# A change to a kernel

A Trainium2 kernel in raw Bass. Each change is traced through the code before it is run; then its result is given, and at the end why.

## The inputs

From the reference program:

~~~python
kernel_name = 'mk_cond_resid_d1_seqx_r4_12d635'
_drawn_inputs = setup_inputs
def setup_inputs(seed: int=0):
    np.random.seed(seed)
    _w = jnp.asarray
    def _rec_inputs():
        import jax
        import jax.numpy as jnp
        _rk = jax.random.key(seed)
        x = -7.109e-05 + 0.9999 * jax.random.normal(jax.random.fold_in(_rk, 1), (32, 64, 1024), jnp.float32)
        _lenS = 64 - jax.random.randint(jax.random.fold_in(_rk, 7), (32,), 0, max(1, 64 // 4) + 1, jnp.int32)
        _lenS2 = 64 - jax.random.randint(jax.random.fold_in(_rk, 8), (32,), 0, max(1, 64 // 4) + 1, jnp.int32)
        condB_scale = 0.000342416 + 0.0128191 * jax.random.normal(jax.random.fold_in(_rk, 11), (32,), jnp.float32)
        itok_Bx4096x4096_0_255 = jax.random.randint(jax.random.fold_in(_rk, 12), (32, 1024, 1024), 0, 64, jnp.int32)
        condB_wscale = jax.random.uniform(jax.random.fold_in(_rk, 13), (32,), jnp.float32, 0.0, 0.00091742)
        itok_Bx4096_0_255 = jax.random.randint(jax.random.fold_in(_rk, 15), (32, 1024), 0, 64, jnp.int32)
        condB_bscale = jax.random.uniform(jax.random.fold_in(_rk, 16), (32,), jnp.float32, 0.0, 0.000800939)
        return (x, condB_scale, itok_Bx4096x4096_0_255, condB_wscale, itok_Bx4096_0_255, condB_bscale, _lenS)
    x, condB_scale, itok_Bx4096x4096_0_255, condB_wscale, itok_Bx4096_0_255, condB_bscale, _lenS = _rec_inputs()
    def _L0_cond_setup():
        import jax, jax.numpy as jnp
        import numpy as np
        key = jax.random.key(seed)
        ks = jax.random.split(key, 10)
        N, OUT, IN = (8, 1024, 1024)
        B, S = (8, 512)
        return {'x': jax.random.normal(ks[0], (B, S, IN), dtype=jnp.float32), 'weight': jax.random.normal(ks[1], (OUT, IN), dtype=jnp.float32) * 0.02, 'bias': jax.random.normal(ks[2], (OUT,), dtype=jnp.float32) * 0.02, 'scale': jax.random.normal(ks[3], (N,), dtype=jnp.float32) * 0.01, 'wq': jax.random.randint(ks[4], (N, OUT, IN), 0, 64, dtype=jnp.int32), 'wscale': jax.random.uniform(ks[5], (N,), dtype=jnp.float32) * 0.001, 'wzp': jax.random.randint(ks[6], (N,), 0, 64, dtype=jnp.int32), 'bq': jax.random.randint(ks[7], (N, OUT), 0, 64, dtype=jnp.int32), 'bscale': jax.random.uniform(ks[8], (N,), dtype=jnp.float32) * 0.001, 'bzp': jax.random.randint(ks[9], (N,), 0, 64, dtype=jnp.int32)}
    _L0_cond_all = _L0_cond_setup()
    _L0_cond_in = {k: v for k, v in _L0_cond_all.items() if k in ('weight', 'bias')}
    del _L0_cond_all
    return {'x': x, 'condB_scale': condB_scale, 'itok_Bx4096x4096_0_255': itok_Bx4096x4096_0_255, 'condB_wscale': condB_wscale, 'itok_Bx4096_0_255': itok_Bx4096_0_255, 'condB_bscale': condB_bscale, '_lenS': _lenS, 'L0_cond_weight': _L0_cond_in['weight'], 'L0_cond_bias': _L0_cond_in['bias']}
def setup_inputs(seed=0):
    import zlib
    import numpy as np
    out = dict(_drawn_inputs(seed))
    spreads = {}
    factors = {'condB_scale': 38.424,
     'condB_wscale': 200.0,
     'condB_bscale': 200.0,
     'L0_cond_weight': 200.0,
     'L0_cond_bias': 200.0}
    for name, (base, spread) in spreads.items():
        noise = np.random.default_rng([zlib.crc32(name.encode()), seed]).standard_normal(out[name].shape)
        drawn = base * np.exp(spread * noise) if base else spread * noise
        out[name] = jnp.asarray(drawn.astype(out[name].dtype))
    for name, factor in factors.items():
        out[name] = (out[name] * factor).astype(out[name].dtype)
    return out
~~~

## The kernel

This version passes the check below.

~~~python
from contextlib import ExitStack
import concourse.bass as bass
from concourse import mybir
ALU = mybir.AluOpType
ACT = mybir.ActivationFunctionType
AX = mybir.AxisListType
F32 = mybir.dt.float32
I32 = mybir.dt.int32
P = 128
F = 4
G = P // F
R = 4
H = P // 2
V = 6
LATE = 4
BANK = 512
BIG = 4
RING = 5
X_TILE = 4
def cond_linear_residual(nc: bass.Bass, x, scale, wq, wscale, bq, bscale, zp, weight, bias, out):
    N, OUT, IN = wq.shape
    TOK = x.shape[0] * x.shape[1]
    KT = IN // P
    TT = TOK // P
    QT = BANK // P
    Q = TT // QT
    NB = OUT // P
    SLOT = 2 * IN
    NF = N // F
    BLOCKS = OUT // P - V // 2
    TILES = BLOCKS * NF
    COLS = BLOCKS * P
    PAIRS = Q // 2
    assert Q == 4 and N % F == 0 and TT % X_TILE == 0 and NF > RING + 1 and P == R * G and H == 2 * G and V > 3
    x_rows = x.rearrange("b s k -> (b s) k").rearrange("(p t) k -> p t k", t=TT)
    out_rows = out.rearrange("b s o -> (b s) o").rearrange("(p t) o -> p t o", t=TT)
    ctx = ExitStack()
    with ctx:
        def sb(name, shape, dt=F32):
            return ctx.enter_context(nc.sbuf_tensor(name, shape, dt))
        def sem(name):
            return ctx.enter_context(nc.semaphore(name))
        ring = sb("ring", [P, BIG, 2, SLOT], I32)
        xT = sb("xT", [P, KT, TOK])
        wgt = sb("wgt", [P, IN])
        folded = sb("folded", [P, 2, BANK])
        WT = sb("WT", [P, KT * P])
        yT = sb("yT", [P, BANK])
        y = sb("y", [P, TT, OUT])
        ident = sb("ident", [P, P])
        fold = sb("fold", [P, G])
        group = sb("group", [P, F])
        coef_f = sb("coef_f", [P, NF])
        zp_sum = sb("zp_sum", [P, 1])
        b_cols = sb("b_cols", [P, 3])
        b_coef = sb("b_coef", [P, F])
        b_col = sb("b_col", [P, BLOCKS + V])
        acc = ctx.enter_context(nc.psum_tensor("acc", [P, Q, BANK], F32))
        turn = ctx.enter_context(nc.psum_tensor("turn", [P, 4, BANK], F32))
        tile_loaded = [sem(f"tile_loaded{s}") for s in range(BIG)]
        small_loaded = [sem(f"small_loaded{s}") for s in range(RING)]
        x_loaded = [sem(f"x_loaded{i}") for i in range(TT // X_TILE)]
        wgt_loaded = sem("wgt_loaded")
        stage_loaded = sem("stage_loaded")
        coefs_loaded = sem("coefs_loaded")
        bias_loaded = sem("bias_loaded")
        bscale_loaded = sem("bscale_loaded")
        zeroed = sem("zeroed")
        picked = sem("picked")
        ident_ready = sem("ident_ready")
        resid_in_wgt = sem("resid_in_wgt")
        stage_zeroed = sem("stage_zeroed")
        resid_added = sem("resid_added")
        setup = sem("setup")
        row_ready = sem("row_ready")
        coef_spread = sem("coef_spread")
        coef_ready = sem("coef_ready")
        b_rows_ready = sem("b_rows_ready")
        b_done = sem("b_done")
        b_taken = sem("b_taken")
        x_turned = sem("x_turned")
        xT_ready = sem("xT_ready")
        summed = sem("summed")
        wgt_read = sem("wgt_read")
        w_added = sem("w_added")
        w_folded = sem("w_folded")
        w_turned = sem("w_turned")
        last_multiplied = sem("last_multiplied")
        half_folded = sem("half_folded")
        half_ready = sem("half_ready")
        WT_ready = sem("WT_ready")
        bank_done = sem("bank_done")
        yT_ready = sem("yT_ready")
        y_turned = sem("y_turned")
        banks_free = sem("banks_free")
        stored = sem("stored")
        block = ctx.enter_context(nc.Block())
        BC = OUT // F
        b_rows = folded[:, 0, 0:BC]
        bq_rows = folded[:, 0, BC:2 * BC].bitcast(I32)
        bias_row = WT[0:1, 0:OUT]
        pick = yT[:, 0:P].rearrange("p (a c) -> p a c", a=F)
        def in_row(at, width):
            return yT[0:1, P + at * N:P + at * N + width]
        scale_row, wscale_row, bscale_row = in_row(0, N), in_row(1, N), in_row(2, N)
        zp_row = in_row(3, N).bitcast(I32)
        zp_terms = in_row(4, N)
        coef_row = in_row(5, N + 1)
        b_spread = folded[0:1, 1, 0:3 * N * F].rearrange("p (i n f) -> p i n f", i=3, n=N)
        ones_row = folded[0:1, 1, 3 * N * F:3 * N * F + P]
        coef = acc[:, Q - 1, 0:N + 1]
        b_spread_to = acc[:, Q - 1, 2 * N:2 * N + 3]
        def x_turn(t):
            return turn[:, t % 2 * 2:t % 2 * 2 + 2, :].rearrange("p s f -> p (s f)")
        PART = R * IN // TT
        def big_tile(t):
            return ring[:, t % BIG, :, :].rearrange("p h f -> p (h f)")
        def parted(tile):
            return tile.rearrange("p (t f) -> p t f", f=PART)
        block_W = y[:, :, OUT - PART:OUT]
        def block_W_half(j, h):
            at = (j * IN + h * BANK) // PART
            return y[:, at:at + BANK // PART, OUT - PART:OUT]
        def block_WT():
            return WT[:, :].rearrange("k (j o) -> k j o", o=P)
        def banks_of(n):
            return n * Q
        def halves_of(n):
            return n * 2
        BANKS = banks_of(BLOCKS)
        HALVES = halves_of(BLOCKS)
        first_free = TILES % BIG
        small_places = [(first_free, 0), ((first_free + 1) % BIG, 0), ((first_free + 1) % BIG, 1),
                        ((first_free + 2) % BIG, 0), ((first_free + 2) % BIG, 1)]
        stage = ring[:, first_free, 1, :].bitcast(F32)
        def W(v):
            return ring[:, (first_free + 3) % BIG, v % 2, :].bitcast(F32)
        last_product = W(V)
        def half_of(pairs, s):
            return pairs.rearrange("p (r k) -> p r k", r=2)[:, :, s * (IN // 2):(s + 1) * (IN // 2)]
        def small_tile(s):
            place, half = small_places[s % RING]
            return ring[:, place, half, :]
        def unit_WT(v):
            return (WT if v % 2 else wgt)[:, 0:KT * H].rearrange("k (j o) -> k j o", o=H)
        def unit_yT(b):
            return wgt[:, KT * H:KT * H + BANK] if b else yT[:, :]
        def y_bank(v, b):
            at = COLS + v * H
            return y[:, 2 * b * QT:2 * (b + 1) * QT, at:at + H].rearrange("p (h t) o -> p t h o", h=2)
        def bank(v, b):
            return v % 2 * PAIRS + b
        def as_bank(v, b):
            return acc[:, bank(v, b), :].rearrange("p (t h o) -> p t h o", h=2, o=H)
        def last_bank(q):
            return (bank(V - 1, 0) + q) % Q
        def last_yT(q):
            return unit_yT(q % 2)[:, 0:BANK // 2]
        def last_turned(q):
            return acc[:, last_bank(q), 0:BANK // 2].rearrange("p (t h o) -> p t h o", h=2, o=H)
        def last_y(q):
            return y[:, q * QT:(q + 1) * QT, OUT - H:OUT].rearrange("p (h t) o -> p t h o", h=2)
        def last_added(s):
            return turn[:, (V - 1 + s) % 2, 0:BANK // 2]
        def last_folded(s):
            return folded[:, 0, s * BANK // 2:(s + 1) * BANK // 2]
        def last_w_turned(s):
            return turn[:, 2 + (V - 1 + s) % 2, 0:BANK // 2].rearrange("k (j r c) -> k j r c", r=2, c=G)
        def last_WT(s):
            return unit_WT(V - 1)[:, s * KT // 2:(s + 1) * KT // 2, :].rearrange("k j (c r) -> k j r c", r=2)
        def unit_rows(v):
            return slice(COLS + v * H, COLS + (v + 1) * H)
        @block.sync
        def _(sp):
            for i in range(TT // X_TILE):
                sp.dma_start(y[:, i * X_TILE:(i + 1) * X_TILE, :], x_rows[:, i * X_TILE:(i + 1) * X_TILE, :]
                             ).then_inc(x_loaded[i], 16)
            for t in range(TILES):
                n, i = t // NF, t % NF
                if t >= BIG:
                    sp.wait_ge(summed, t - BIG + 1)
                sp.dma_start(big_tile(t),
                             wq[i:N:NF, n * P:(n + 1) * P, :].rearrange("a (c r) k -> c a (r k)", r=R)
                             ).then_inc(tile_loaded[t % BIG], 16)
                if n and i == BIG - 1:
                    sp.wait_ge(wgt_read, n)
                    sp.dma_start(wgt[:, :], weight[n * P:(n + 1) * P, :]).then_inc(wgt_loaded, 16)
            def load_stage(v):
                sp.dma_start(stage[0:P:F, :], weight[unit_rows(v), :].rearrange("(c r) k -> c (r k)", r=2)
                             ).then_inc(stage_loaded, 16)
            for s in range(V * NF):
                v, i = s // NF, s % NF
                sp.wait_ge(summed, TILES + s - RING + 1 if s >= RING else TILES - BIG + 1 + (s + 1) // 2)
                sp.dma_start(small_tile(s), wq[i:N:NF, unit_rows(v), :].rearrange("a (c r) k -> c a (r k)", r=2)
                             ).then_inc(small_loaded[s % RING], 16)
                if s == 0:
                    sp.wait_ge(stage_zeroed, 1)
                    load_stage(0)
                if i == RING and v + 1 < V:
                    sp.wait_ge(summed, TILES + v * NF + 1)
                    load_stage(v + 1)
            sp.wait_ge(banks_free, BANKS + (V - 2) * PAIRS)
            sp.dma_start(out_rows[:, :, 0:OUT - P], y[:, :, 0:OUT - P]).then_inc(stored, 16)
            for q in range(Q):
                sp.wait_ge(banks_free, BANKS + (V - 1) * PAIRS + q + 1)
                sp.dma_start(out_rows[:, q * QT:(q + 1) * QT, OUT - P:],
                             y[:, q * QT:(q + 1) * QT, OUT - P:]).then_inc(stored, 16)
            sp.wait_ge(stored, 16 * (1 + Q))
        @block.gpsimd
        def _(pool):
            nc.gpsimd.memset(ident[:, :], 0.0).then_inc(zeroed, 1)
            nc.gpsimd.memset(pick, 0.0).then_inc(zeroed, 1)
            nc.gpsimd.memset(ones_row[:, :], 1.0).then_inc(row_ready, 1)
            pool.wait_ge(zeroed, 2)
            nc.gpsimd.affine_select(out=ident[:, :], in_=ident[:, :], compare_op=ALU.not_equal, fill=1.0,
                                    base=0, pattern=[[-1, P]], channel_multiplier=1).then_inc(ident_ready, 1)
            for a in range(F):
                nc.gpsimd.affine_select(out=pick[:, a, :], in_=pick[:, a, :], compare_op=ALU.not_equal, fill=1.0,
                                        base=-a, pattern=[[-F, G]], channel_multiplier=1).then_inc(picked, 1)
            pool.wait_ge(ident_ready, 1)
            for n in range(BLOCKS):
                pool.wait_ge(wgt_loaded, 16 * (n + 1))
                diag = wgt[:, n * P:(n + 1) * P]
                nc.gpsimd.tensor_tensor(diag, diag, ident[:, :], ALU.add).then_inc(resid_in_wgt, 1)
            pool.wait_ge(summed, TILES - BIG + 1)
            nc.gpsimd.memset(stage[:, :], 0.0).then_inc(stage_zeroed, 1)
            for v in range(V):
                pool.wait_ge(stage_loaded, 16 * (v + 1))
                for r in range(2):
                    at = r * IN + COLS + v * H + r
                    diag = stage[:, at:at + H - 1:2]
                    nc.gpsimd.tensor_tensor(diag, diag, ident[:, 0:P:F], ALU.add).then_inc(resid_added, 1)
        @block.vector
        def _(dve):
            dve.wait_ge(picked, F)
            nc.vector.reduce_sum(fold[:, :], pick.rearrange("p a c -> p c a"), axis=AX.X).then_inc(setup, 1)
            nc.vector.reduce_sum(group[:, :], pick, axis=AX.X).then_inc(setup, 1)
            dve.wait_ge(coefs_loaded, 3 * 16)
            nc.vector.tensor_tensor(coef_row[:, 0:N], scale_row[:, :], wscale_row[:, :], ALU.mult).then_inc(row_ready, 1)
            nc.vector.tensor_tensor(zp_terms[:, :], scale_row[:, :], zp_row[:, :], ALU.mult).then_inc(setup, 1)
            dve.wait_ge(setup, 3)
            nc.vector.reduce_sum(coef_row[:, N:N + 1], zp_terms[:, :], axis=AX.X).then_inc(row_ready, 1)
            dve.wait_ge(bscale_loaded, 16)
            for i, row in enumerate((scale_row, bscale_row, zp_row)):
                nc.vector.tensor_copy(b_spread[:, i, :, :],
                                      row[:, :].rearrange("p (n f) -> p n f", f=1).to_broadcast([1, N, F])
                                      ).then_inc(row_ready, 1)
            dve.wait_ge(coef_spread, 1)
            nc.vector.tensor_scalar(coef_f[:, :], coef[:, 0:NF], group[:, 0:1], None, ALU.mult).then_inc(coef_ready, 1)
            nc.vector.tensor_copy(zp_sum[:, :], coef[:, N:N + 1]).then_inc(setup, 1)
            for a in range(1, F):
                dve.wait_ge(coef_ready, a)
                nc.vector.scalar_tensor_tensor(
                    out=coef_f[:, :], in0=coef[:, a * NF:(a + 1) * NF], scalar=group[:, a:a + 1], in1=coef_f[:, :],
                    op0=ALU.mult, op1=ALU.add).then_inc(coef_ready, 1)
            dve.wait_ge(coef_ready, F)
            dve.wait_ge(setup, 4)
            def bias_rows():
                nc.vector.tensor_copy(b_cols[:, :], b_spread_to).then_inc(setup, 1)
                dve.wait_ge(setup, 5)
                nc.vector.tensor_scalar(b_coef[:, :], group[:, :], b_cols[:, 0:1], None, ALU.mult).then_inc(b_rows_ready, 1)
                dve.wait_ge(bias_loaded, 2 * 16)
                nc.vector.tensor_scalar(b_rows, bq_rows, b_cols[:, 1:2], b_cols[:, 2:3],
                                        ALU.mult, ALU.add).then_inc(b_rows_ready, 1)
            for t in range(TILES):
                n, i = t // NF, t % NF
                if t == BIG - 1:
                    bias_rows()
                if i == 0:
                    if n:
                        dve.wait_ge(w_added, halves_of(n))
                    else:
                        dve.wait_ge(x_turned, TT)
                    dve.wait_ge(tile_loaded[t % BIG], 16 * (t // BIG + 1))
                    nc.vector.tensor_scalar(block_W, parted(big_tile(t)), coef_f[:, 0:1], None,
                                            ALU.mult).then_inc(summed, 1)
                else:
                    dve.wait_ge(tile_loaded[t % BIG], 16 * (t // BIG + 1))
                    dve.wait_ge(summed, t)
                    nc.vector.scalar_tensor_tensor(out=block_W, in0=parted(big_tile(t)), scalar=coef_f[:, i:i + 1],
                                                   in1=block_W, op0=ALU.mult, op1=ALU.add).then_inc(summed, 1)
            for s in range(V * NF - 1):
                v, i = s // NF, s % NF
                part = W(v)
                if i == 0:
                    dve.wait_ge(resid_added, 2 * (v + 1))
                    if v >= 2:
                        dve.wait_ge(w_added, HALVES + v - 1)
                    else:
                        dve.wait_ge(summed, TILES)
                dve.wait_ge(small_loaded[s % RING], 16 * (s // RING + 1))
                if i:
                    dve.wait_ge(summed, TILES + s)
                nc.vector.scalar_tensor_tensor(
                    out=part, in0=small_tile(s), scalar=coef_f[:, i:i + 1],
                    in1=part if i else stage[:, :], op0=ALU.mult, op1=ALU.add).then_inc(summed, 1)
            s = V * NF - 1
            dve.wait_ge(w_added, HALVES + V - 1)
            dve.wait_ge(small_loaded[s % RING], 16 * (s // RING + 1))
            for h in range(2):
                nc.vector.tensor_scalar(half_of(last_product, h), half_of(small_tile(s), h),
                                        coef_f[:, NF - 1:NF], None, ALU.mult).then_inc(last_multiplied, 1)
            dve.wait_ge(w_added, HALVES + V + 1)
            nc.vector.tensor_scalar(last_folded(1), last_added(1), zp_sum[:, 0:1], None, ALU.add).then_inc(half_folded, 1)
            dve.wait_ge(w_turned, HALVES + V + 1)
            nc.vector.tensor_copy(last_WT(1), last_w_turned(1)).then_inc(half_ready, 1)
            for q in range(Q):
                dve.wait_ge(y_turned, BANKS + (V - 1) * PAIRS + q + 1)
                nc.vector.tensor_copy(last_y(q), last_turned(q)).then_inc(banks_free, 1)
        @block.tensor
        def _(pe):
            pe.wait_ge(ident_ready, 1)
            for t in range(TT):
                if t == X_TILE:
                    pe.wait_ge(row_ready, 6)
                    for i in range(3):
                        nc.tensor.matmul(b_spread_to[:, i:i + 1], b_spread[:, i, :, :].rearrange("p n f -> p (n f)"),
                                         ones_row[:, 0:1], start=True, stop=True)
                    nc.tensor.matmul(coef, ones_row[:, :], coef_row[:, :], start=True, stop=True).then_inc(coef_spread, 1)
                if t % X_TILE == 0:
                    pe.wait_ge(x_loaded[t // X_TILE], 16)
                if t >= 2:
                    pe.wait_ge(xT_ready, t - 1)
                for k in range(KT):
                    mm = nc.tensor.transpose(x_turn(t)[:, k * P:(k + 1) * P],
                                             y[:, t, k * P:(k + 1) * P], ident[:, :])
                mm.then_inc(x_turned, 1)
            pe.wait_ge(b_rows_ready, 2)
            def bias_of(to, first):
                rows = to.shape[0]
                f, at = first // BC, first % BC
                nc.tensor.matmul(to, b_rows[:, at:at + rows], b_coef[:, f:f + 1], start=True, stop=False)
                return nc.tensor.matmul(to, bias_row[:, first:first + rows], ones_row[:, 0:1], start=False, stop=True)
            for n in range(BLOCKS):
                bias_of(acc[:, 0, n:n + 1], n * P)
            for v in range(V):
                for p0 in range(0, P, H):
                    mm = bias_of(acc[p0:p0 + H, 0, BLOCKS + v:BLOCKS + v + 1], COLS + v * H)
            mm.then_inc(b_done, 1)
            pe.wait_ge(xT_ready, TT)
            pe.wait_ge(setup, 1)
            def add_wgt(n):
                pe.wait_ge(resid_in_wgt, n + 1)
                for h in range(2):
                    if n:
                        pe.wait_ge(w_folded, halves_of(n - 1) + h + 1)
                    for j in range(R):
                        mm = nc.tensor.matmul(turn[j * G:(j + 1) * G, h, :], ident[:, j:P:R],
                                              wgt[:, h * BANK:(h + 1) * BANK], start=True, stop=False)
                mm.then_inc(wgt_read, 1)
            def add_block(n):
                pe.wait_ge(summed, (n + 1) * NF)
                for h in range(2):
                    for j in range(R):
                        mm = nc.tensor.matmul(turn[j * G:(j + 1) * G, h, :], fold[:, :], block_W_half(j, h),
                                              start=False, stop=True)
                    mm.then_inc(w_added, 1)
            def turn_block(n):
                for h in range(2):
                    pe.wait_ge(w_folded, halves_of(n) + h + 1)
                    if n:
                        pe.wait_ge(WT_ready, halves_of(n - 1) + h + 1)
                    for m in range(KT // 2):
                        mm = nc.tensor.transpose(turn[:, 2 + h, m * P:(m + 1) * P], folded[:, h, m * P:(m + 1) * P],
                                                 ident[:, :])
                    mm.then_inc(w_turned, 1)
            def block_back(n, q):
                pe.wait_ge(yT_ready, banks_of(n) + q + 1)
                for t in range(QT):
                    mm = nc.tensor.transpose(acc[:, q, t * P:(t + 1) * P], yT[:, t * P:(t + 1) * P], ident[:, :])
                mm.then_inc(y_turned, 1)
            def keep_warm(n):
                pe.wait_ge(summed, (n + 2) * NF - 1)
                pe.wait_ge(banks_free, banks_of(n) + 1)
                for k in range(4):
                    nc.tensor.matmul(acc[:, 0, :], xT[:, k, 0:P], xT[:, k, 0:BANK], start=True, stop=True)
            def add_w(v):
                pe.wait_ge(summed, TILES + (v + 1) * NF)
                pe.wait_ge(w_folded, HALVES + v - 1)
                for j in range(4):
                    rows = W(v)[:, j % 2 * IN:(j % 2 + 1) * IN].rearrange("p (m h k) -> p h m k", h=2, k=P)
                    mm = nc.tensor.matmul(turn[j * G:(j + 1) * G, v % 2, :], fold[:, :], rows[:, j // 2, :, :],
                                          start=True, stop=True)
                mm.then_inc(w_added, 1)
            def turn_w(v):
                pe.wait_ge(w_folded, HALVES + v + 1)
                pe.wait_ge(WT_ready, HALVES + v - 1)
                for m in range(KT // 2):
                    mm = nc.tensor.transpose(turn[:, 2 + v % 2, m * P:(m + 1) * P], folded[:, 0, m * P:(m + 1) * P],
                                             ident[:, :])
                mm.then_inc(w_turned, 1)
            def turn_back(v, b):
                pe.wait_ge(yT_ready, BANKS + v * PAIRS + b + 1)
                for t in range(QT):
                    mm = nc.tensor.transpose(acc[:, bank(v, b), t * P:(t + 1) * P],
                                             unit_yT(b)[:, t * P:(t + 1) * P], ident[:, :])
                mm.then_inc(y_turned, 1)
            def add_last():
                v = V - 1
                pe.wait_ge(w_folded, HALVES + v)
                pe.wait_ge(summed, TILES + V * NF - 1)
                for s in range(2):
                    add_half(W(v), s, start=True, stop=False)
                for s in range(2):
                    pe.wait_ge(last_multiplied, s + 1)
                    add_half(last_product, s, start=False, stop=True).then_inc(w_added, 1)
            def add_half(of, s, start, stop):
                for j in range(4):
                    rows = of[:, j % 2 * IN:(j % 2 + 1) * IN].rearrange("p (m h k) -> p h m k", h=2, k=P)
                    mm = nc.tensor.matmul(last_added(s)[j * G:(j + 1) * G, :], fold[:, :],
                                          rows[:, j // 2, 2 * s:2 * s + 2, :], start=start, stop=stop)
                return mm
            def turn_last():
                for s in range(2):
                    if s == 0:
                        pe.wait_ge(w_folded, HALVES + V)
                    else:
                        pe.wait_ge(half_folded, 1)
                    for m in range(2):
                        mm = nc.tensor.transpose(turn[:, 2 + (V - 1 + s) % 2, m * P:(m + 1) * P],
                                                 last_folded(s)[:, m * P:(m + 1) * P], ident[:, :])
                    mm.then_inc(w_turned, 1)
            add_wgt(0)
            add_block(0)
            turn_block(0)
            pe.wait_ge(b_taken, 1)
            for n in range(BLOCKS):
                for q in range(Q):
                    if n + 1 == BLOCKS and q == Q - 1:
                        add_w(0)
                    if n:
                        pe.wait_ge(banks_free, banks_of(n - 1) + q + 1)
                    for k in range(KT):
                        if q == 0 and k % (KT // 2) == 0:
                            pe.wait_ge(WT_ready, halves_of(n) + k // (KT // 2) + 1)
                        mm = nc.tensor.matmul(acc[:, q, :], block_WT()[:, k, :], xT[:, k, q * BANK:(q + 1) * BANK],
                                              start=(k == 0), stop=(k == KT - 1))
                    mm.then_inc(bank_done, 1)
                    if q:
                        block_back(n, q - 1)
                if n + 1 < BLOCKS:
                    add_wgt(n + 1)
                    block_back(n, Q - 1)
                    if n + 2 == BLOCKS:
                        keep_warm(n)
                    add_block(n + 1)
                    turn_block(n + 1)
                else:
                    turn_w(0)
                    block_back(n, Q - 1)
            for v in range(V - 1):
                pe.wait_ge(WT_ready, HALVES + v + 1)
                for b in range(PAIRS):
                    pe.wait_ge(banks_free, BANKS + (v - 2) * PAIRS + b + 1)
                    for k in range(KT):
                        if v + 1 < LATE and b and k == KT // 2:
                            add_w(v + 1)
                            turn_back(v, 0)
                        for h in range(2):
                            at = (2 * b + h) * BANK
                            mm = nc.tensor.matmul(acc[h * H:(h + 1) * H, bank(v, b), :], unit_WT(v)[:, k, :],
                                                  xT[:, k, at:at + BANK], start=(k == 0), stop=(k == KT - 1))
                    mm.then_inc(bank_done, 1)
                if v + 1 < LATE:
                    turn_w(v + 1)
                    turn_back(v, 1)
                elif v + 2 < V:
                    add_w(v + 1)
                    turn_back(v, 0)
                    turn_w(v + 1)
                    turn_back(v, 1)
                else:
                    add_last()
                    turn_back(v, 0)
                    turn_last()
                    turn_back(v, 1)
            def back(q):
                pe.wait_ge(yT_ready, BANKS + (V - 1) * PAIRS + q + 1)
                for t in range(QT // 2):
                    mm = nc.tensor.transpose(acc[:, last_bank(q), t * P:(t + 1) * P],
                                             last_yT(q)[:, t * P:(t + 1) * P], ident[:, :])
                mm.then_inc(y_turned, 1)
            pe.wait_ge(WT_ready, HALVES + V)
            for q in range(Q):
                pe.wait_ge(banks_free, BANKS + (V - 3 if q < PAIRS else V - 2) * PAIRS + q % PAIRS + 1)
                for k in range(KT):
                    if q == 0 and k == KT // 2:
                        pe.wait_ge(half_ready, 1)
                    for h in range(2):
                        at = q * BANK + h * (BANK // 2)
                        mm = nc.tensor.matmul(acc[h * H:(h + 1) * H, last_bank(q), 0:BANK // 2],
                                              unit_WT(V - 1)[:, k, :], xT[:, k, at:at + BANK // 2],
                                              start=(k == 0), stop=(k == KT - 1))
                mm.then_inc(bank_done, 1)
                if q:
                    back(q - 1)
            back(Q - 1)
        @block.scalar
        def _(act):
            def row(v):
                return v.rearrange("(a n) -> a n", a=1)
            act.dma_start(scale_row[:, :], row(scale)).then_inc(coefs_loaded, 16)
            act.dma_start(wscale_row[:, :], row(wscale)).then_inc(coefs_loaded, 16)
            act.dma_start(zp_row[:, :], row(zp)).then_inc(coefs_loaded, 16)
            act.dma_start(bscale_row[:, :], row(bscale)).then_inc(bscale_loaded, 16)
            act.dma_start(wgt[:, :], weight[0:P, :]).then_inc(wgt_loaded, 16)
            act.dma_start(bq_rows, bq.rearrange("n (f k) -> (n f) k", f=F)).then_inc(bias_loaded, 16)
            act.dma_start(bias_row, row(bias)).then_inc(bias_loaded, 16)
            for t in range(TT):
                act.wait_ge(x_turned, t + 1)
                nc.scalar.copy(xT[:, :, t * P:(t + 1) * P],
                               x_turn(t).rearrange("k (j p) -> k j p", p=P)).then_inc(xT_ready, 1)
            act.wait_ge(b_done, 1)
            nc.scalar.copy(b_col[:, :], acc[:, 0, 0:BLOCKS + V]).then_inc(b_taken, 1)
            act.wait_ge(b_taken, 1)
            act.wait_ge(setup, 4)
            def take_folded_block(n):
                for h in range(2):
                    act.wait_ge(w_added, halves_of(n) + h + 1)
                    if n:
                        act.wait_ge(w_turned, halves_of(n - 1) + h + 1)
                    nc.scalar.activation(folded[:, h, :], turn[:, h, :], ACT.Identity,
                                         bias=zp_sum[:, 0:1]).then_inc(w_folded, 1)
            def take_block(n):
                for h in range(2):
                    act.wait_ge(w_turned, halves_of(n) + h + 1)
                    nc.scalar.copy(
                        block_WT()[:, h * KT // 2:(h + 1) * KT // 2, :].rearrange("k j (c r) -> k j r c", r=R),
                        turn[:, 2 + h, :].rearrange("k (j r c) -> k j r c", r=R, c=G)).then_inc(WT_ready, 1)
            def take_block_product(n, q):
                act.wait_ge(bank_done, banks_of(n) + q + 1)
                if n or q:
                    act.wait_ge(y_turned, banks_of(n) + q)
                nc.scalar.activation(yT[:, :], acc[:, q, :], ACT.Identity, bias=b_col[:, n:n + 1]).then_inc(yT_ready, 1)
            def take_block_result(n, q):
                act.wait_ge(y_turned, banks_of(n) + q + 1)
                nc.scalar.copy(y[:, q * QT:(q + 1) * QT, n * P:(n + 1) * P],
                               acc[:, q, :].rearrange("p (t o) -> p t o", o=P)).then_inc(banks_free, 1)
            def take_folded(v):
                act.wait_ge(w_added, HALVES + v + 1)
                act.wait_ge(w_turned, HALVES + v)
                nc.scalar.activation(folded[:, 0, :], turn[:, v % 2, :], ACT.Identity,
                                     bias=zp_sum[:, 0:1]).then_inc(w_folded, 1)
            def take_w(v):
                act.wait_ge(w_turned, HALVES + v + 1)
                nc.scalar.copy(unit_WT(v).rearrange("k j (c r) -> k j r c", r=2),
                               turn[:, 2 + v % 2, :].rearrange("k (j r c) -> k j r c", r=2, c=G)).then_inc(WT_ready, 1)
            def take_product(v, b):
                act.wait_ge(bank_done, BANKS + v * PAIRS + b + 1)
                act.wait_ge(y_turned, BANKS + ((v - 1) * PAIRS + b + 1 if v else 0))
                nc.scalar.activation(unit_yT(b), acc[:, bank(v, b), :], ACT.Identity,
                                     bias=b_col[:, BLOCKS + v:BLOCKS + v + 1]).then_inc(yT_ready, 1)
            def take_result(v, b):
                act.wait_ge(y_turned, BANKS + v * PAIRS + b + 1)
                nc.scalar.copy(y_bank(v, b), as_bank(v, b)).then_inc(banks_free, 1)
            take_folded_block(0)
            take_block(0)
            for n in range(BLOCKS):
                take_block_product(n, 0)
                for q in range(1, Q - 1):
                    take_block_product(n, q)
                    take_block_result(n, q - 1)
                if n + 1 == BLOCKS:
                    take_folded(0)
                take_block_product(n, Q - 1)
                if n + 1 == BLOCKS:
                    take_w(0)
                take_block_result(n, Q - 2)
                take_block_result(n, Q - 1)
                if n + 1 < BLOCKS:
                    take_folded_block(n + 1)
                    take_block(n + 1)
            for v in range(V - 1):
                take_product(v, 0)
                if v + 1 < LATE:
                    take_folded(v + 1)
                    take_product(v, 1)
                    take_w(v + 1)
                elif v + 2 < V:
                    take_product(v, 1)
                    take_folded(v + 1)
                    take_w(v + 1)
                else:
                    take_product(v, 1)
                    act.wait_ge(w_added, HALVES + V)
                    act.wait_ge(w_turned, HALVES + V - 1)
                    nc.scalar.activation(last_folded(0), last_added(0), ACT.Identity,
                                         bias=zp_sum[:, 0:1]).then_inc(w_folded, 1)
                    act.wait_ge(w_turned, HALVES + V)
                    nc.scalar.copy(last_WT(0), last_w_turned(0)).then_inc(WT_ready, 1)
                take_result(v, 0)
                take_result(v, 1)
            for q in range(Q):
                act.wait_ge(y_turned, BANKS + ((V - 1) * PAIRS + q - 1 if q >= 2 else (V - 2) * PAIRS + q + 1))
                act.wait_ge(bank_done, BANKS + (V - 1) * PAIRS + q + 1)
                nc.scalar.activation(last_yT(q), acc[:, last_bank(q), 0:BANK // 2], ACT.Identity,
                                     bias=b_col[:, BLOCKS + V - 1:BLOCKS + V]).then_inc(yT_ready, 1)
_INS = ['x', 'condB_scale', 'itok_Bx4096x4096_0_255', 'condB_wscale', 'itok_Bx4096_0_255', 'condB_bscale',
        '_lenS', 'L0_cond_weight', 'L0_cond_bias']
_OUTS = [((32, 64, 1024), 'float32')]
def kernel(**inputs):
    import numpy as _np
    import concourse.bacc as _bacc
    from concourse import mybir as _mybir
    from concourse.bass_utils import run_bass_kernel_spmd as _run
    nc = _bacc.Bacc("TRN2", target_bir_lowering=False, num_devices=1)
    arrays, args = {}, []
    for name in _INS:
        a = _np.ascontiguousarray(inputs[name])
        arrays[f"in_{name}_dram"] = a
        args.append(nc.dram_tensor(f"in_{name}_dram", a.shape, _mybir.dt.from_np(a.dtype), kind="ExternalInput").ap())
    for i, (shape, dtype) in enumerate(_OUTS):
        dt = _mybir.dt.from_np(_np.dtype(dtype))
        args.append(nc.dram_tensor(f"out_{i}_dram", shape, dt, kind="ExternalOutput").ap())
    cond_linear_residual(nc, *args)
    r = _run(nc, [arrays], core_ids=[0])
    got = tuple(r.results[0][f"out_{i}_dram"] for i in range(len(_OUTS)))
    return got[0]
~~~

## The check

Each version is built for the chip and then run in the instruction-level simulator with its race detector on. The run must end, and the outputs must be finite and agree with the reference within bounds. A version can fail by a data race, a semaphore race, a deadlock, NaN or inf, wrong values, a read of memory that it has not written, or a refusal by the build. The simulator fills memory that was never written with NaN and refuses most reads of bytes that still belong to an earlier tile.

## Change 1, to the kernel above

~~~diff
--- before.py
+++ after.py
@@ -11,7 +11,7 @@
 G = P // F
 R = 4
 H = P // 2
-V = 6
+V = 8
 LATE = 4
 BANK = 512
 BIG = 4
@@ -93,6 +93,8 @@
         yT_ready = sem("yT_ready")
         y_turned = sem("y_turned")
         banks_free = sem("banks_free")
+        final_back = sem("final_back")
+        final_taken = sem("final_taken")
         stored = sem("stored")
         block = ctx.enter_context(nc.Block())
         BC = OUT // F
@@ -158,6 +160,12 @@
             return unit_yT(q % 2)[:, 0:BANK // 2]
         def last_turned(q):
             return acc[:, last_bank(q), 0:BANK // 2].rearrange("p (t h o) -> p t h o", h=2, o=H)
+        def final_half(of, s):
+            return of[:, s * P:(s + 1) * P]
+        def final_turned(s):
+            return turn[:, s, 0:P].rearrange("p (h o) -> p h o", h=2)
+        def final_y(s):
+            return y[:, (Q - 1) * QT:, OUT - H:OUT].rearrange("p (h t) o -> p t h o", h=2)[:, s, :, :]
         def last_y(q):
             return y[:, q * QT:(q + 1) * QT, OUT - H:OUT].rearrange("p (h t) o -> p t h o", h=2)
         def last_added(s):
@@ -199,13 +207,24 @@
                 if i == RING and v + 1 < V:
                     sp.wait_ge(summed, TILES + v * NF + 1)
                     load_stage(v + 1)
+            def store(q, start, stop):
+                sp.dma_start(out_rows[:, q * QT:(q + 1) * QT, start:stop],
+                             y[:, q * QT:(q + 1) * QT, start:stop]).then_inc(stored, 16)
             sp.wait_ge(banks_free, BANKS + (V - 2) * PAIRS)
-            sp.dma_start(out_rows[:, :, 0:OUT - P], y[:, :, 0:OUT - P]).then_inc(stored, 16)
-            for q in range(Q):
-                sp.wait_ge(banks_free, BANKS + (V - 1) * PAIRS + q + 1)
-                sp.dma_start(out_rows[:, q * QT:(q + 1) * QT, OUT - P:],
-                             y[:, q * QT:(q + 1) * QT, OUT - P:]).then_inc(stored, 16)
-            sp.wait_ge(stored, 16 * (1 + Q))
+            store(2, 0, OUT - P)
+            store(1, 0, OUT - P)
+            sp.wait_ge(banks_free, BANKS + (V - 1) * PAIRS)
+            store(3, 0, OUT - H)
+            sp.wait_ge(banks_free, BANKS + (V - 1) * PAIRS + 1)
+            store(0, 0, OUT)
+            sp.wait_ge(banks_free, BANKS + (V - 1) * PAIRS + 2)
+            store(1, OUT - P, OUT)
+            sp.wait_ge(banks_free, BANKS + (V - 1) * PAIRS + 3)
+            store(2, OUT - P, OUT)
+            sp.wait_ge(banks_free, BANKS + (V - 1) * PAIRS + 4)
+            sp.wait_ge(final_taken, 1)
+            store(3, OUT - H, OUT)
+            sp.wait_ge(stored, 7 * 16)
         @block.gpsimd
         def _(pool):
             nc.gpsimd.memset(ident[:, :], 0.0).then_inc(zeroed, 1)
@@ -304,9 +323,14 @@
             nc.vector.tensor_scalar(last_folded(1), last_added(1), zp_sum[:, 0:1], None, ALU.add).then_inc(half_folded, 1)
             dve.wait_ge(w_turned, HALVES + V + 1)
             nc.vector.tensor_copy(last_WT(1), last_w_turned(1)).then_inc(half_ready, 1)
-            for q in range(Q):
+            def take_last(q):
                 dve.wait_ge(y_turned, BANKS + (V - 1) * PAIRS + q + 1)
                 nc.vector.tensor_copy(last_y(q), last_turned(q)).then_inc(banks_free, 1)
+            take_last(0)
+            take_last(1)
+            take_last(2)
+            dve.wait_ge(final_back, 1)
+            nc.vector.tensor_copy(final_y(0), final_turned(0)).then_inc(banks_free, 1)
         @block.tensor
         def _(pe):
             pe.wait_ge(ident_ready, 1)
@@ -494,7 +518,11 @@
                 mm.then_inc(bank_done, 1)
                 if q:
                     back(q - 1)
-            back(Q - 1)
+            pe.wait_ge(WT_ready, HALVES + V)
+            pe.wait_ge(half_folded, 1)
+            for s in range(2):
+                pe.wait_ge(yT_ready, BANKS + (V - 1) * PAIRS + Q + s)
+                nc.tensor.transpose(turn[:, s, 0:P], final_half(last_yT(Q - 1), s), ident[:, :]).then_inc(final_back, 1)
         @block.scalar
         def _(act):
             def row(v):
@@ -593,8 +621,12 @@
             for q in range(Q):
                 act.wait_ge(y_turned, BANKS + ((V - 1) * PAIRS + q - 1 if q >= 2 else (V - 2) * PAIRS + q + 1))
                 act.wait_ge(bank_done, BANKS + (V - 1) * PAIRS + q + 1)
-                nc.scalar.activation(last_yT(q), acc[:, last_bank(q), 0:BANK // 2], ACT.Identity,
-                                     bias=b_col[:, BLOCKS + V - 1:BLOCKS + V]).then_inc(yT_ready, 1)
+                for s in range(1 if q + 1 < Q else 2):
+                    part = slice(s * P, (s + 1) * P) if q + 1 == Q else slice(0, BANK // 2)
+                    nc.scalar.activation(last_yT(q)[:, part], acc[:, last_bank(q), part], ACT.Identity,
+                                         bias=b_col[:, BLOCKS + V - 1:BLOCKS + V]).then_inc(yT_ready, 1)
+            act.wait_ge(final_back, 2)
+            nc.scalar.copy(final_y(1), final_turned(1)).then_inc(final_taken, 1)
 _INS = ['x', 'condB_scale', 'itok_Bx4096x4096_0_255', 'condB_wscale', 'itok_Bx4096_0_255', 'condB_bscale',
         '_lenS', 'L0_cond_weight', 'L0_cond_bias']
 _OUTS = [((32, 64, 1024), 'float32')]
~~~

### Trace

1. The diff, hunk by hunk.
 - `V = 8`: changes BLOCKS, TILES, COLS, every unit index and the width of `b_col`.
 - New semaphores `final_back` and `final_taken`.
 - New views `final_half`, `final_turned` (PSUM `turn` banks 0 and 1) and `final_y` (SBUF `y`).
 - The SP tail becomes seven `store` calls, with waits on `banks_free`, `final_taken` and `stored`.
 - The vector tail becomes `take_last` for 0..2, then a copy behind `final_back`.
 - The tensor tail replaces `back(Q - 1)` with two transposes into `turn`.
 - The scalar tail splits the last product in two and adds a copy to `final_y(1)`.

2. Constants. N=32, IN=OUT=1024, TT=16, KT=8, QT=4, Q=4, NF=8, PAIRS=2. With V=8: BLOCKS = 8-4 = 4 (was 5), TILES=32, COLS=512, BANKS=16, HALVES=8. The asserts hold: NF 8 > 6 and V > 3. The blocks cover rows 0..511 and the units cover 512+64v up to 1023, so all outputs are covered.

3. Ring places. `first_free = TILES % BIG` is 32%4=0, and was 40%4=0. Places are (0,0),(1,0),(1,1),(2,0),(2,1), stage is (0,1), and W sits in slot 3. The last small tile is s=63, with 63%5=3 giving place (2,0); its wait is `small_loaded[3]` at 16*(12+1). Tiles s=3,8,...,63 are 13 loads on that semaphore, so the count agrees. W(7) is half 1 and `last_product` W(8) is half 0, which W(6) used; DVE waits `w_added, HALVES + V - 1` = 15, that is add_w(0..6), so W(6) has been read by then.

4. Space. ring, xT and y are 65536 each, 196608; wgt, folded and WT add 12288; yT 2048; ident 512; fold 128; group 16, coef_f 32, zp_sum 4, b_cols 12, b_coef 16, b_col 48. The total is 211712 bytes against about 208 KiB. Growth is 4 bytes. Semaphores number 49, below the 256 on the core, of which some are reserved. It fits.

5. Does `y` collide with `block_W`? PART = 4*1024/16 = 256, so block_W is columns 768..1023. Block results reach column 511 only. Units 4..7 write 768 and up. `take_result(4, 0)` waits for unit 4's `y_turned`, and on the tensor queue that follows `add_block(3)`, whose matmuls complete in program order. Closed.

6. The `elif v + 2 < V` arm used to run for v=3 only and now runs for v=3,4,5. Is a repeat safe? Take v=4.
 - Tensor: `add_w(5)` waits summed 32+48 and w_folded 8+4, so unit 3 has left turn bank 1. `turn_back(4, 0)` waits yT_ready 16+8+1. `turn_w(5)` waits w_folded 14 and WT_ready 12 (units 0..3, so turn bank 3 is free).
 - Scalar: product(4,0), product(4,1), `take_folded(5)` (w_added 14, w_turned 13), `take_w(5)` (w_turned 14), then two results.
 - `take_w(5)` overwrites the WT used by unit 3; product(4,1) has already waited for unit 4's bank_done, and unit 3's matmuls precede it.
 - Neither queue waits on something the other issues later.
 - v=5 then waits banks_free 16+6+b+1, results of unit 3. That was met in the pass of v=3.

7. The `else` arm at v=6. `add_last` waits w_folded 8+7 (units 0..6 folded) and summed 32+63=95; DVE makes 63 unit increments, s=0..62. `last_added(0)` is turn bank 7%2=1 and `last_added(1)` is bank 0, both already folded. WT_ready: 8 block halves, take_w(0..6), then `last_WT(0)`: 16 = HALVES+V. Counts agree.

8. Bias. `b_col` has 12 columns, and unit v reads column 4+v, last 11. `bias_of` splits by BC=256: first=960 gives f=3, at=192, rows 64, ending at 256. In bounds. Each two-matmul group closes before the next `start=True` in the bank, so clearing the bits, which the Trainium skill gives as whole bank × quadrants, hurts no open sum.

9. Scalar's last products. For q=3 the waits come before the inner loop: y_turned 16+14+2 (back(1), the previous reader of `unit_yT(1)`) and bank_done 16+14+4. The two pieces write wgt 512..639 and 640..767, and yT_ready goes to 16+14+4, then +5. The tensor waits `BANKS + (V - 1) * PAIRS + Q + s` are 34 and 35. Base 30, with q=0..2 giving 31..33: they match exactly. The second activation writes while the first transpose reads, but in disjoint columns.

10. Are turn banks 0 and 1 free when the transposes write them? Bank 0 was last read by DVE into `last_folded(1)`; `pe.wait_ge(half_folded, 1)` follows that. Bank 1 was last read by ACT into `last_folded(0)`; ACT's next copy, which itself waits for the w_turned caused by that fold, raises WT_ready to 16, and PE waits for it. So both reads precede.

11. Is there a bank collision in the tail? DVE reads bank 0 after final_back 1 while PE may write bank 1: different banks. ACT reads bank 1 after final_back 2. ACT's second activation reads acc bank `last_bank(3)` = (2+3)%4 = 1, which PE no longer writes. DVE's `take_last(2)` reads acc bank 0. No two engines share one bank there.

12. Values of the final half. `back` put yT columns t*128.. into block t, and `last_turned` read (t h o). The new transposes put s=t alone into a bank, viewed as (h o). `final_y(s)` takes y rows 12..15 as (h t) at t=s: rows 12+s and 14+s. Shapes are [128,2,64] on both sides. The row sets {12,14} and {13,15} are disjoint, so the ACT and DVE writes need no order. ACT and DVE may read PSUM and write SBUF; the fp32 transpose writes PSUM.

13. Stores.
 - At banks_free 16+12=28, blocks and units 0..5 are done: columns 0..895. `store(2, 0, 896)` and `store(1, 0, 896)` read only those.
 - At 30, unit 6: `store(3, 0, 960)`.
 - At 31, `last_y(0)`: `store(0, 0, 1024)`.
 - At 32 and 33, columns 896..1023 of q=1 and q=2.
 - At 34 plus final_taken 1, q=3 columns 960..1023.
 
 The pieces tile the output once. Seven DMAs end on `stored` 112, waited in full, so sharing that semaphore does no harm.

14. Can a wait on `banks_free` be met by the wrong engine? ACT makes 16+14=30 increments, DVE four more. DVE's first waits y_turned 31, from back(0), which needs yT_ready 31, and that activation sits behind ACT's last `take_result` on a strict FIFO queue. So 31..34 are DVE's alone, in order. DVE reaches 34 by `final_y(0)`; `y_turned` now stops at 33, and no remaining wait asks for 34, since `take_last(3)` is gone. No hang.

15. Weighing: no fault was found in the unit counts, the tail order or the store coverage. The riskiest new access is the tensor write into `turn[:, s, 0:P]`, closed by the waits on `WT_ready, HALVES + V` and `half_folded, 1`. A pass is forecast, with the remaining doubt on the repeated late arm of the unit loop.

Verdict before the run: it passes the check (chance of passing: 90 in 100).

### Result

The version passed the check. It also gave the right result on a Trainium2 chip.

## Why change 1 passed

A near version failed with a semaphore race:

~~~text
SemaphoreRace: Activation (I-2027) increments semaphore 145:banks_free from 34 to 35 and is not ordered after SP (I-272)'s wait for it >= 31, which can be met by DVE (I-668) (incremented it to 31) and also by this update: on hardware the wait may pass after either.
~~~

From that version to this one:

~~~diff
--- before.py
+++ after.py
@@ -95,4 +95,5 @@
         banks_free = sem("banks_free")
         final_back = sem("final_back")
+        final_taken = sem("final_taken")
         stored = sem("stored")
         block = ctx.enter_context(nc.Block())
@@ -221,5 +222,6 @@
             sp.wait_ge(banks_free, BANKS + (V - 1) * PAIRS + 3)
             store(2, OUT - P, OUT)
-            sp.wait_ge(banks_free, BANKS + (V - 1) * PAIRS + 5)
+            sp.wait_ge(banks_free, BANKS + (V - 1) * PAIRS + 4)
+            sp.wait_ge(final_taken, 1)
             store(3, OUT - H, OUT)
             sp.wait_ge(stored, 7 * 16)
@@ -625,5 +627,5 @@
                                          bias=b_col[:, BLOCKS + V - 1:BLOCKS + V]).then_inc(yT_ready, 1)
             act.wait_ge(final_back, 2)
-            nc.scalar.copy(final_y(1), final_turned(1)).then_inc(banks_free, 1)
+            nc.scalar.copy(final_y(1), final_turned(1)).then_inc(final_taken, 1)
 _INS = ['x', 'condB_scale', 'itok_Bx4096x4096_0_255', 'condB_wscale', 'itok_Bx4096_0_255', 'condB_bscale',
         '_lenS', 'L0_cond_weight', 'L0_cond_bias']
~~~

The tail could most easily have broken in the waits of SP on `banks_free` from 31 to 34, each of which releases a store. ACT raises that semaphore 30 times (16 for the blocks, 14 for units 0 to 6), and DVE raises it four more times. DVE's first raise waits for `y_turned` 31. That comes from `back(0)`, which needs an activation that ACT issues after its last `take_result`. So 31 to 34 belong to DVE alone, in order.

The near version ended ACT with `nc.scalar.copy(final_y(1), final_turned(1)).then_inc(banks_free, 1)`. That copy waits only for `final_back`, and neither PE's last transposes nor ACT's last products wait for any `take_last`. The message says that this raise, from 34 to 35 in the run, could also meet SP's wait for 31. `store(0, 0, OUT)` could then read `y` before `last_y(0)` was written; that outcome was not run.

In this version the copy raises `final_taken`, and SP adds `sp.wait_ge(final_taken, 1)` before `store(3, OUT - H, OUT)`. The rule, from the message and the version that passed: a wait must not be reachable by a later increment that is ordered neither after the wait nor after the raise meant to meet it. The earlier kernel kept it because DVE alone made the last four raises.

The trace in hindsight. The forecast was right. Step 14 decided it: it asked whether `banks_free` can be met by the wrong engine and found ACT with 30 raises and DVE with 31 to 34. Step 13 names the separate wait on `final_taken`. Recounted and agreeing: 211712 bytes, 49 semaphores, 13 loads on `small_loaded[3]`, `yT_ready` 34 and 35, `y_turned` ending at 33, seven stores for 112. The doubt left in step 15, the late arm running for v=3, 4 and 5, is settled for the checker by the pass, and the chip gave the right result. No step rested on left-out lines.

To carry over. When the tail of a kernel is split between two engines, list for each wait on a shared counting semaphore every engine that may still raise it, and check that each later raise is ordered after that wait, or after the raise meant to meet it, as DVE's own raises to 32, 33 and 34 are here; a total that adds up does not show it.
